# A change to a kernel

A Trainium2 kernel in Tile for eight cores. Each change is traced through the code before it is run; then its result is given, and at the end why.

## The inputs

From the reference program:

~~~python
kernel_name = 'mk_adj_resnorm_d2_adj_r2_282e44'
~~~

The reference program's inputs, by name, type and shape, before any split over the cores:

~~~text
x: bfloat16 [8, 1024, 128]
adj: bfloat16 [1024, 1024]
L0_gnn_W1: bfloat16 [128, 256]
L0_gnn_W2: bfloat16 [256, 512]
L0_gnn_W3: bfloat16 [512, 128]
L1_gnn_Wg0: bfloat16 [128, 128]
L1_gnn_bg0: bfloat16 [128]
L1_gnn_Wg1: bfloat16 [128, 128]
L1_gnn_bg1: bfloat16 [128]
L1_gnn_Wih: bfloat16 [4, 512, 128]
L1_gnn_Whh: bfloat16 [4, 512, 128]
L1_gnn_bih: bfloat16 [4, 512]
L1_gnn_bhh: bfloat16 [4, 512]
~~~

## The kernel

This version passes the check below.

~~~python
from contextlib import ExitStack
import concourse.bass as bass
import concourse.tile as tile
from concourse import mybir
from concourse.replica_groups import get_cc_xor_peer_info
ENG = mybir.EngineType
BF = mybir.dt.bfloat16
F32 = mybir.dt.float32
ACT = mybir.ActivationFunctionType
ALU = mybir.AluOpType
PSUM = bass.MemoryType.PSUM
P = 128
EPS = 1e-5
STREAMS = ((0, 384), (384, 768), (768, 1024))
GATES = (1, 0, 3, 2)
def input_shard_spec():
    return {"x": (("core_a", "core_b", "hbm"), None, None)}
def kernel(tc, ins, outs):
    nc = tc.nc
    out = outs[0]
    x, adj = ins["x"], ins["adj"]
    with (
        tc.tile_pool(name="const", bufs=1) as const,
        tc.tile_pool(name="work", bufs=2) as work,
        tc.tile_pool(name="cell", bufs=4) as cell,
    ):
        ones = const.tile([P, 512], BF, name="ones")
        nc.vector.memset(ones[:], 1.0)
        xs = const.tile([P, 8, P], BF, name="xs")
        nc.scalar.dma_start(out=xs[:], in_=x[0].rearrange("(t p) f -> p t f", p=P))
        w1 = const.tile([P, 256], BF, name="w1")
        nc.scalar.dma_start(out=w1[:], in_=ins["L0_gnn_W1"][:, :])
        at = const.tile([P, 8, 1024], BF, name="at")
        wt = const.tile([P, 8, 1024], BF, name="wt")
        for nt in range(8):
            nc.sync.dma_start_transpose(
                out=at[:, :, nt * P:(nt + 1) * P], in_=adj[nt * P:(nt + 1) * P, :]
            )
        w2 = const.tile([P, 2, 512], BF, name="w2")
        nc.sync.dma_start(out=w2[:], in_=ins["L0_gnn_W2"].rearrange("(k p) h -> p k h", p=P))
        w3 = const.tile([P, 4, P], BF, name="w3")
        nc.sync.dma_start(out=w3[:], in_=ins["L0_gnn_W3"].rearrange("(k p) h -> p k h", p=P))
        wg = []
        for l in range(2):
            t = const.tile([P, P], BF, name=f"wg{l}")
            nc.sync.dma_start(out=t[:], in_=ins[f"L1_gnn_Wg{l}"][:, :])
            wg.append(t)
        bg0 = const.tile([P, P], BF, name="bg0")
        nc.sync.dma_start(out=bg0[:], in_=ins["L1_gnn_bg0"].rearrange("(o h) -> o h", o=1).to_broadcast([P, P]))
        bg1_all = const.tile([P, P], BF, name="bg1_all")
        nc.sync.dma_start(out=bg1_all[:], in_=ins["L1_gnn_bg1"].rearrange("(o h) -> o h", o=1).to_broadcast([P, P]))
        wihT = const.tile([P, 1, 2048], BF, name="wihT")
        whhT = const.tile([P, 1, 1536], BF, name="whhT")
        nc.sync.dma_start_transpose(out=wihT[:], in_=ins["L1_gnn_Wih"].rearrange("s g h -> (s g) h"))
        nc.sync.dma_start_transpose(out=whhT[:], in_=ins["L1_gnn_Whh"][1:4].rearrange("s g h -> (s g) h"))
        bias = const.tile([P, 2048], BF, name="bias")
        nc.gpsimd.memset(bias[:], 0.0)
        nc.sync.dma_start(out=bias[0:1, :], in_=ins["L1_gnn_bih"].rearrange("(o s) g -> o (s g)", o=1))
        nc.sync.dma_start(out=bias[1:2, :], in_=ins["L1_gnn_bhh"].rearrange("(o s) g -> o (s g)", o=1))
        mhalf = const.tile([P, 8], F32, name="mhalf")
        nc.vector.memset(mhalf[:], -0.5)
        frac = const.tile([P, 1], BF, name="frac")
        nc.vector.memset(frac[:], 1.0 / P)
        ident = const.tile([P, P], BF, name="ident")
        nc.gpsimd.memset(ident[:], 1.0)
        nc.gpsimd.affine_select(
            out=ident[:], in_=ident[:], pattern=[[-1, P]], base=0, channel_multiplier=1,
            compare_op=ALU.is_equal, fill=0.0,
        )
        warm = work.tile([P, 1], BF, name="warm")
        nc.scalar.activation(warm[:], ones[:, 0:1], ACT.Sigmoid)
        early = const.tile([P, 2, 2, P], BF, name="early")
        late = const.tile([P, 3, 2, P], BF, name="late")
        mine = [early[:], late[:, 0], late[:, 1], late[:, 2]]
        every = [const.tile([P, 8, 2, 2, P], BF, name="every0")]
        every += [const.tile([P, 8, 2, P], BF, name=f"every{i}") for i in range(1, 4)]
        def centered(t, k, name):
            s = work.tile([P, k], F32, name="s" + name)
            for i in range(0, k, 2):
                nc.vector.tensor_reduce(
                    out=s[:, i:i + 2], in_=t[:, i:i + 2, :], axis=mybir.AxisListType.X, op=ALU.add, negate=True
                )
            nc.vector.tensor_scalar_mul(out=s[:], in0=s[:], scalar1=1.0 / P)
            c = const.tile([P, k, P], BF, name="c" + name)
            nc.gpsimd.tensor_tensor(
                out=c[:], in0=t[:], in1=s[:].rearrange("p (k o) -> p k o", o=1).to_broadcast([P, k, P]), op=ALU.add
            )
            return c
        yb = const.tile([P, 1024], BF, name="yb")
        sq = const.tile([P, 1024], BF, name="sq")
        u0 = const.tile([P, 8, P], BF, name="u0")
        rstd = const.tile([P, 8], F32, name="rstd")
        toss = const.tile([P, 2], F32, name="toss")
        h0T = const.tile([P, 1024], BF, name="h0T")
        u1 = const.tile([P, 8, P], BF, name="u1")
        x1T = const.tile([P, 1024], BF, name="x1T")
        epst = const.tile([P, 1], F32, name="epst")
        nc.vector.memset(epst[:], EPS)
        cmat = const.tile([P, P + 1], BF, name="cmat")
        nc.gpsimd.memset(cmat[:, P:], 1.0 / P)
        nc.gpsimd.tensor_scalar(out=cmat[:, :P], in0=ident[:], scalar1=1.0 / P, scalar2=None, op0=ALU.subtract)
        H = const.tile([P, 1024], BF, name="H")
        last = const.tile([P, 256], BF, name="last")
        psum = ExitStack()
        banks = psum.enter_context(tc.tile_pool(name="banks", bufs=8, space=PSUM))
        if True:
            free = [banks.tile([P, 512], F32, name="bank") for _ in range(8)]
            a2p = [[free.pop(0) for nh in range(2)] for c in range(2)]
            def mm():
                free.append(free.pop(0))
                return free[-1]
            def take():
                return free.pop(0)
            ps = mm()
            for i in range(8):
                nc.tensor.matmul(ps[:], lhsT=ones[:, :P], rhs=ones[:], start=True, stop=True)
            h1 = const.tile([P, 8, 256], BF, name="h1")
            def layer2(i):
                for nh in range(i // 4 + 1):
                    hi = min(i + 1, nh * 4 + 4)
                    for c in range(2):
                        nc.tensor.matmul(
                            a2p[c][nh][:, :hi * P - nh * 512], lhsT=h1[:, i, c * P:(c + 1) * P],
                            rhs=wt[:, i, nh * 512:hi * P], start=i == nh * 4, stop=i == 7, skip_group_check=True,
                        )
                    if nh == i // 4:
                        for mt in range(i):
                            for c in range(2):
                                nc.tensor.matmul(
                                    a2p[c][nh][:, i * P - nh * 512:(i + 1) * P - nh * 512],
                                    lhsT=h1[:, mt, c * P:(c + 1) * P], rhs=wt[:, mt, i * P:(i + 1) * P],
                                    start=False, stop=False, skip_group_check=True,
                                )
            manual = ExitStack()
            manual.enter_context(tc.manual_schedule(engines={ENG.PE, ENG.Activation, ENG.DVE, ENG.Pool, ENG.SP}))
            a1s = [None] * 8
            def layer1(nt):
                ns = slice(nt * P, (nt + 1) * P)
                nc.vector.tensor_tensor(out=wt[:, :, ns], in0=at[:, :, ns], in1=at[:, :, ns], op=ALU.mult)
                ps = mm()
                for mt in range(8):
                    nc.tensor.matmul(ps[:, :P], lhsT=xs[:, mt, :], rhs=wt[:, mt, ns], start=mt == 0, stop=mt == 7)
                a1s[nt] = work.tile([P, P], BF, name="a1")
                nc.scalar.activation(a1s[nt][:], ps[:, :P], ACT.Copy)
            def expand1(nt):
                ps = mm()
                nc.tensor.matmul(ps[:, :256], lhsT=a1s[nt][:], rhs=w1[:], start=True, stop=True)
                nc.scalar.activation(h1[:, nt, :], ps[:, :256], ACT.Relu)
            xT = const.tile([P, 512], BF, name="xT")
            xcT = const.tile([P, 512], BF, name="xcT")
            def turn():
                ps = mm()
                for mt in range(4):
                    nc.tensor.matmul(ps[:, mt * P:(mt + 1) * P], lhsT=xs[:, mt, :], rhs=ident[:], start=True, stop=True)
                nc.scalar.activation(xT[:], ps[:], ACT.Copy)
            def center():
                ps = mm()
                nc.tensor.matmul(ps[:], lhsT=cmat[:, :P], rhs=xT[:], start=True, stop=True)
                nc.scalar.activation(xcT[:], ps[:], ACT.Copy)
            for nt in range(8):
                layer1(nt)
                if nt == 0:
                    turn()
                if nt:
                    expand1(nt - 1)
                if nt == 1:
                    center()
                if nt > 1:
                    layer2(nt - 2)
            expand1(7)
            layer2(6)
            layer2(7)
            xc = centered(xs[:, 4:8, :], 4, "x")
            w3c = centered(w3, 4, "w")
            s3 = const.tile([P, 8, P], BF, name="s3")
            a2 = const.tile([P, 2, 1024], BF, name="a2")
            h2 = const.tile([P, 4, 1024], BF, name="h2")
            def evac_relu(eng, out, ps):
                if eng:
                    nc.vector.tensor_scalar_max(out=out, in0=ps, scalar1=0.0)
                else:
                    nc.scalar.activation(out, ps, ACT.Relu)
            def evac(eng, out, ps):
                if eng:
                    nc.vector.tensor_copy(out=out, in_=ps)
                else:
                    nc.scalar.activation(out, ps, ACT.Copy)
            def hidden(nh, hcs):
                ns = slice(nh * 512, nh * 512 + 512)
                for hc in hcs:
                    ps = mm()
                    for k in range(2):
                        nc.tensor.matmul(ps[:], lhsT=w2[:, k, hc * P:(hc + 1) * P], rhs=a2[:, k, ns], start=k == 0, stop=k == 1)
                    evac_relu(hc % 2, h2[:, hc, ns], ps[:])
            def support(nh):
                ps = mm()
                for q in range(4):
                    nt = nh * 4 + q
                    for k in range(4):
                        nc.tensor.matmul(
                            ps[:, q * P:(q + 1) * P], lhsT=h2[:, k, nt * P:(nt + 1) * P], rhs=w3c[:, k, :],
                            start=k == 0, stop=k == 3,
                        )
                evac(1 - nh, s3[:, nh * 4:nh * 4 + 4, :], ps[:].rearrange("p (a b) -> p a b", a=4))
            def aggregate(pt, lhs, w, lo, hi, mts, start=False):
                for mt in mts:
                    nc.tensor.matmul(
                        pt, lhsT=lhs[:, mt, :], rhs=w[:, mt, lo:hi], start=start and mt == 0, stop=mt == 7,
                        skip_group_check=True,
                    )
            for nh in range(2):
                for c in range(2):
                    evac(c, a2[:, c, nh * 512:nh * 512 + 512], a2p[c][nh][:])
            free += [t for pair in a2p for t in pair]
            hidden(0, range(4))
            hidden(1, range(4))
            support(0)
            support(1)
            nc.scalar.activation(toss[:, 0:1], s3[:, 4, 0:1], ACT.Sqrt, bias=epst[:], scale=0.0)
        yp = [None] * 4
        def third(nh, m0):
            for g in range(2):
                q = nh * 2 + g
                if m0 == 0:
                    yp[q] = mm()[:, :256]
                    for i in range(2 * nh):
                        nc.tensor.matmul(
                            yp[q][:, i * P:i * P + P], lhsT=xc[:, q * 2 + i - 4, :], rhs=ident[:], start=i == 0, stop=False,
                            skip_group_check=True,
                        )
                aggregate(yp[q], s3, wt, q * 256, q * 256 + 256, range(m0, m0 + 4), start=nh == 0)
        def squares(q):
            qs = slice(q * 256, q * 256 + 256)
            nc.scalar.activation(sq[:, qs], yp[q] if q > 1 else yb[:, qs], ACT.Square)
        def plain(eng, q):
            qs = slice(q * 256, q * 256 + 256)
            if q < 2:
                nc.vector.tensor_tensor(out=yb[:, qs], in0=yp[q], in1=xcT[:, qs], op=ALU.add)
            else:
                evac(eng, yb[:, qs], yp[q])
        def scale(nh):
            ts = slice(nh * 4, nh * 4 + 4)
            vp = mm()
            for q in range(4):
                lo = nh * 512 + q * P
                nc.tensor.matmul(vp[:, q:q + 1], lhsT=sq[:, lo:lo + P], rhs=frac[:], start=True, stop=True)
            nc.scalar.activation(rstd[:, ts], vp[:, :4], ACT.Sqrt, bias=epst[:])
            nc.vector.reciprocal(out=rstd[:, ts], in_=rstd[:, ts])
        def first_weights(nh):
            ps = mm()
            for q in range(4):
                lo = nh * 512 + q * P
                nc.tensor.matmul(ps[:, q * P:(q + 1) * P], lhsT=yb[:, lo:lo + P], rhs=wg[0][:], start=True, stop=True)
            for q in range(4):
                nt = nh * 4 + q
                nc.vector.scalar_tensor_tensor(
                    out=u0[:, nt, :], in0=ps[:, q * P:(q + 1) * P], scalar=rstd[:, nt:nt + 1], in1=bg0[:],
                    op0=ALU.mult, op1=ALU.add,
                )
        row = nc.dram_tensor("rstd_row", [1024], F32)
        rstd_all = const.tile([P, 1024], F32, name="rstd_all")
        def residual():
            nc.sync.dma_start(out=row[:].rearrange("(t p) -> p t", p=P), in_=rstd[:])
            nc.sync.dma_start(out=rstd_all[:], in_=row[:].rearrange("(o n) -> o n", o=1).to_broadcast([P, 1024]))
            nc.gpsimd.tensor_tensor(out=x1T[:], in0=yb[:], in1=rstd_all[:], op=ALU.mult)
        third(0, 0)
        third(0, 4)
        plain(1, 0)
        squares(0)
        plain(1, 1)
        squares(1)
        third(1, 0)
        scale(0)
        first_weights(0)
        third(1, 4)
        squares(2)
        squares(3)
        plain(0, 2)
        plain(1, 3)
        hp = [None] * 4
        def first(nh, m0, m1):
            for mt in range(m0, m1):
                for g in range(2):
                    q = nh * 2 + g
                    if mt == 0:
                        hp[q] = mm()[:, :256]
                    aggregate(hp[q], u0, at, q * 256, q * 256 + 256, (mt,), start=True)
        up = [None] * 4
        def rectify(nh):
            for g in range(2):
                q = nh * 2 + g
                evac_relu(g, h0T[:, q * 256:q * 256 + 256], hp[q])
        def second_weights(nh):
            for g in range(2):
                q = nh * 2 + g
                up[q] = mm()
                for i in range(2):
                    nt = q * 2 + i
                    nc.tensor.matmul(
                        up[q][:, i * P:i * P + P], lhsT=h0T[:, nt * P:(nt + 1) * P], rhs=wg[1][:], start=True, stop=True
                    )
                nc.vector.tensor_tensor(
                    out=u1[:, q * 2:q * 2 + 2, :], in0=up[q][:, :256].rearrange("p (a b) -> p a b", a=2),
                    in1=bg1_all[:].rearrange("p (o h) -> p o h", o=1).to_broadcast([P, 2, P]), op=ALU.add,
                )
        first(0, 0, 4)
        scale(1)
        first_weights(1)
        residual()
        nc.scalar.activation(toss[:, 1:2], rstd[:, 4:5], ACT.Sigmoid)
        first(1, 0, 4)
        first(0, 4, 8)
        rectify(0)
        first(1, 4, 7)
        second_weights(0)
        first(1, 7, 8)
        rectify(1)
        sp = [None] * 3
        def second(i, m0):
            lo, hi = STREAMS[i]
            if m0 == 0:
                sp[i] = take() if i == 2 else mm()
            aggregate(sp[i][:, :hi - lo], u1, at, lo, hi, range(m0, m0 + 4), start=m0 == 0)
        def settle(i, eng):
            lo, hi = STREAMS[i]
            evac_relu(eng, H[:, lo:hi], sp[i][:, :hi - lo])
        slots = [(1, 0, q * 256, 256, {}) for q in range(4)]
        for p in (2, 3, 4):
            parts = STREAMS if p > 2 else [(q * 256, q * 256 + 256) for q in range(4)]
            states = [{} for _ in parts]
            slots += [(p, t, lo // p, hi // p - lo // p, st) for t in range(p) for (lo, hi), st in zip(parts, states)]
        last_slot = len(slots) - 1
        gate = [None] * len(slots)
        held = [None] * len(slots)
        tmp = [{} for _ in slots]
        def columns(i):
            p, t, w0, nw, _ = slots[i]
            return H[:, p * w0 + t:p * w0 + t + p * (nw - 1) + 1:p]
        def biases(i, first=True):
            p, t, w0, nw, _ = slots[i]
            if p == 1:
                held[i] = pair = [take() for _ in range(2)]
                view = pair[0].rearrange("p (a b) -> p a b", a=2)
                gate[i] = ([None, view[:, 0, :], view[:, 1, :], pair[1][:, :256]], view)
            else:
                held[i] = [take()]
                view = held[i][0].rearrange("p (a b) -> p a b", a=4)[:, :, :nw]
                gate[i] = ([view[:, s, :] for s in range(4)], view[:, 0 if t else 1:3, :])
            if first:
                for s in (0, 1, 2, 3)[t == 0:]:
                    bias_of(i, s)
        def bias_of(i, s):
            p, t, w0, nw, _ = slots[i]
            col = (p - 1) * 512 + GATES[s] * P
            nc.tensor.matmul(
                gate[i][0][s], lhsT=bias[:, col:col + P], rhs=ones[:, :nw], start=s == (t == 0) or (p == 1 and s == 3),
                stop=False, skip_group_check=True,
            )
        def inputs(i):
            p, t, w0, nw, _ = slots[i]
            late = held[i] is None
            if late:
                biases(i, False)
            for s in (0, 1, 2, 3)[t == 0:]:
                if late:
                    bias_of(i, s)
                col = (p - 1) * 512 + GATES[s] * P
                nc.tensor.matmul(
                    gate[i][0][s], lhsT=wihT[:, 0, col:col + P], rhs=columns(i), start=False, stop=t == 0,
                    skip_group_check=True,
                )
        def carried(i):
            p, t, w0, nw, st = slots[i]
            if t:
                for s in range(4):
                    col = (p - 2) * 512 + GATES[s] * P
                    nc.tensor.matmul(
                        gate[i][0][s], lhsT=whhT[:, 0, col:col + P], rhs=st["h"], start=False, stop=True,
                        skip_group_check=True,
                    )
        PARTED = 3
        def gates(i, before=None):
            p, t, w0, nw, _ = slots[i]
            sg = tmp[i]["sg"] = cell.tile([P, 3, 256], BF, name="sg")
            gg = tmp[i]["gg"] = cell.tile([P, 256], BF, name="gg")
            first = 0 if t else 1
            most = 2 if p >= PARTED else 3
            nc.scalar.activation(sg[:, first:most, :nw], gate[i][1][:, :most - first, :], ACT.Sigmoid)
            if before is not None:
                squash(before)
            nc.scalar.activation(gg[:, :nw], gate[i][0][3], ACT.Tanh)
            if most == 3:
                free.extend(held[i])
        def output_gate(i):
            p, t, w0, nw, _ = slots[i]
            if p >= PARTED:
                nc.scalar.activation(tmp[i]["sg"][:, 2, :nw], gate[i][0][2], ACT.Sigmoid)
                free.extend(held[i])
        def products(i):
            p, t, w0, nw, st = slots[i]
            sg, gg = tmp[i]["sg"], tmp[i]["gg"]
            c = tmp[i]["c"] = cell.tile([P, 256], BF, name="c")
            if t:
                fc = tmp[i]["fc"] = cell.tile([P, 256], BF, name="fc")
                ig = tmp[i]["ig"] = cell.tile([P, 256], BF, name="ig")
                nc.vector.tensor_tensor(out=fc[:, :nw], in0=sg[:, 0, :nw], in1=st["c"], op=ALU.mult)
                nc.vector.tensor_tensor(out=ig[:, :nw], in0=sg[:, 1, :nw], in1=gg[:, :nw], op=ALU.mult)
            else:
                nc.vector.tensor_tensor(out=c[:, :nw], in0=sg[:, 1, :nw], in1=gg[:, :nw], op=ALU.mult)
            st["c"] = c[:, :nw]
        def total(i):
            p, t, w0, nw, st = slots[i]
            if t:
                fc, ig = tmp[i]["fc"], tmp[i]["ig"]
                nc.vector.tensor_tensor(out=tmp[i]["c"][:, :nw], in0=fc[:, :nw], in1=ig[:, :nw], op=ALU.add)
        def squash(i):
            nw = slots[i][3]
            tmp[i]["tc"] = cell.tile([P, 256], BF, name="tc_")
            nc.scalar.activation(tmp[i]["tc"][:, :nw], tmp[i]["c"][:, :nw], ACT.Tanh)
        def output(i):
            p, t, w0, nw, st = slots[i]
            if t < p - 1:
                h = cell.tile([P, 256], BF, name="h")
                st["h"] = dst = h[:, :nw]
            else:
                dst = last[:, w0:w0 + nw] if p == 4 else columns(i)
            nc.vector.tensor_tensor(out=dst, in0=tmp[i]["sg"][:, 2, :nw], in1=tmp[i]["tc"][:, :nw], op=ALU.mult)
        zs, msq, fin, mvs = [None] * 3, [None] * 3, [None] * 6, [None] * 6
        def group(t, g):
            v = t[:].rearrange("p (a j q) -> p a q j", a=2, q=4)
            return v[:, :, 2, :] if g == 2 else v[:, g, 0:2, :]
        def quads(t, half):
            return t[:, half * 512:half * 512 + 512].rearrange("p (j q) -> p q j", q=4)
        def add_first(g):
            zs[g] = z = cell.tile([P, 2, 2, P], BF, name="z")
            nc.gpsimd.tensor_tensor(out=z[:, 0], in0=group(H, g), in1=group(x1T, g), op=ALU.add)
        def square_first(g):
            z = zs[g]
            nc.gpsimd.tensor_tensor(out=z[:, 1], in0=z[:, 0], in1=z[:, 0], op=ALU.mult)
        PARTS = ((0, 0), (96, 0), (160, 32))
        def spans(g):
            return [(w, 96) for w, _ in PARTS] if g == 2 else [(0, P), (P, P)]
        def rows_first(g):
            z = zs[g][:, 0].rearrange("p b c -> p (b c)")
            fin[g] = take()
            for r, (w, k) in enumerate(spans(g)):
                nc.tensor.matmul(
                    fin[g][:k, r * (P + 1):(r + 1) * (P + 1)], lhsT=z[:, w:w + k], rhs=cmat[:], start=True, stop=True
                )
        def squares_first(g):
            z = zs[g][:, 1].rearrange("p b c -> p (b c)")
            msq[g] = take() if g == 2 else fin[g][:, 500:]
            for r, (w, k) in enumerate(spans(g)):
                nc.tensor.matmul(
                    msq[g][:k, r:r + 1], lhsT=z[:, w:w + k], rhs=cmat[:, P:], start=True, stop=True
                )
        def row_view(g):
            return fin[g][:, :3 * (P + 1)].rearrange("p (r c) -> p r c", r=3)
        def variance_first(g):
            mvs[g] = cell.tile([P, 4], F32, name="mv")
            k, n = (96, 3) if g == 2 else (P, 2)
            mv, mean = mvs[g][:k, :n], row_view(g)[:k, :n, P]
            nc.vector.tensor_copy(out=mv, in_=mean)
            yield
            nc.vector.tensor_tensor(out=mv, in0=mv, in1=mean, op=ALU.mult)
            yield
            nc.vector.scalar_tensor_tensor(
                out=mv, in0=msq[g][:k, :n], scalar=EPS, in1=mv, op0=ALU.add, op1=ALU.subtract
            )
            yield
        def power(i, k):
            mv = mvs[i][:P if i < 2 else 96, :k]
            nc.gpsimd.tensor_tensor(out=mv, in0=mv, in1=mhalf[:P if i < 2 else 96, :k], op=ALU.pow)
        def scale_first(g, r):
            nc.vector.tensor_scalar_mul(out=early[:, g, r], in0=row_view(g)[:, r, :P], scalar1=mvs[g][:, r:r + 1])
            if r:
                free.append(fin[g])
        def scale_third(last_part):
            if last_part:
                nc.scalar.activation(late[:96, 2, 0, :], row_view(2)[:96, 2, :P], ACT.Copy, scale=mvs[2][:96, 2:3])
            else:
                nc.vector.tensor_tensor(
                    out=late[:96, 0:2, 0, :], in0=row_view(2)[:96, 0:2, :P],
                    in1=mvs[2][:96, :2].rearrange("p (a o) -> p a o", o=1).to_broadcast([96, 2, P]), op=ALU.mult,
                )
        def prepare(k):
            fin[3 + k] = take()
            nc.vector.memset(fin[3 + k][:96, P:P + 1], (P * EPS) ** 0.5)
        def rows_last(k):
            w, ps = PARTS[k][0], fin[3 + k]
            nc.tensor.matmul(ps[:96, :P], lhsT=x1T[:, 4 * w + 3:4 * (w + 96):4], rhs=cmat[:, :P], start=True, stop=False)
            nc.tensor.matmul(ps[:96, :P], lhsT=last[:, w:w + 96], rhs=cmat[:, :P], start=False, stop=True)
        def variance_last(k):
            mvs[3 + k] = cell.tile([P, 4], F32, name="mv")
            sq = cell.tile([P, P + 1], BF, name="sq")
            nc.scalar.activation(
                sq[:96], fin[3 + k][:96, :P + 1], ACT.Square, scale=P ** -0.5, accum_out=mvs[3 + k][:96, 0:1]
            )
        def scale_last(k):
            nc.vector.tensor_scalar_mul(out=late[:96, k, 1, :], in0=fin[3 + k][:96, :P], scalar1=mvs[3 + k][:96, 0:1])
        def late_piece(k, lo, hi):
            w = PARTS[k][0]
            to = out.rearrange("r (w q) f -> w r q f", q=4)[w + lo:w + hi, :, 2:4]
            return late[lo:hi, k], every[1 + k][lo:hi], to
        def early_piece(half):
            return early[:, half], every[0][:, :, half], early_out[half]
        early_out = [out[:, h * 512:h * 512 + 512].rearrange("r (w q) f -> w r q f", q=4)[:, :, 0:2] for h in range(2)]
        PIECES = [early_piece(0), early_piece(1), late_piece(0, 0, 48), late_piece(0, 48, 96),
                  late_piece(1, 0, 48), late_piece(1, 48, 96), late_piece(2, 32, 96)]
        LOCAL = len(PIECES)
        def keep_early():
            nc.sync.dma_start(out=out[0].rearrange("(h w q) f -> w h q f", h=2, q=4)[:, :, 0:2], in_=early[:])
        def keep_late():
            nc.sync.dma_start(
                out=out[0, :768].rearrange("(k w q) f -> w k q f", k=2, q=4)[:, :, 2:4], in_=late[:96, 0:2]
            )
        def fetch(n):
            _, there, to = PIECES[n]
            cc.wait_inc(cc.sems[n], 80, acquire=[there[:, 1:8]])
            nc.sync.dma_start(out=to[:, 1:8], in_=there[:, 1:8])
        def send(pieces, engines=(ENG.Pool,), then=None):
            for arm in tc.SwitchCoreId(list(engines)):
                rk = arm.logical % 8
                if rk == 0:
                    if 0 in pieces:
                        cc.wait_entry_barrier(synchronizes=[t[:] for t in every])
                    if then:
                        then()
                    continue
                peer = get_cc_xor_peer_info(arm.logical, rk, node_id_4=arm.node_id_4)
                for n in pieces:
                    here, there, _ = PIECES[n]
                    cc.remote_dma(
                        there[:, rk], here, remote_sem=cc.sems[n], pid=peer.peer_pid,
                        routing_id=peer.peer_routing_id, dma_engine_mask=peer.peer_dma_mask, local_sem=cc.sems[LOCAL],
                    )
                if len(PIECES) - 1 in pieces:
                    cc.wait_inc(
                        cc.sems[LOCAL], len(PIECES) * bin(peer.peer_dma_mask).count("1"),
                        acquire_for_writing=[early[:], late[:]], block_collective=True,
                    )
        def fetch_late():
            for n in (2, 3, 4, 5, 6):
                fetch(n)
            nc.sync.dma_start(out=PIECES[6][2][:, 0], in_=PIECES[6][0])
        biases(0)
        second(0, 0)
        second_weights(1)
        second(1, 0)
        second(0, 4)
        settle(0, 1)
        second(1, 4)
        settle(1, 0)
        inputs(0)
        inputs(1)
        inputs(2)
        second(2, 0)
        second(2, 4)
        v = [variance_first(g) for g in range(3)]
        final = ExitStack()
        order = [0, 1, 2, 4, 3, 5, 6, 8, 7] + list(range(9, len(slots)))
        sooner = {10: [12, 13, 14], 11: [15], 12: [16, 17], 19: [21, 22, 23], 20: [24], 21: [25, 26]}
        behind = {1: [4], 2: [3], 4: [5], 3: [6, 8], 5: [9], 6: [7], 8: [10], 7: [11],
                  10: [12], 11: [13], 12: [14], 13: [15], 14: [16, 17], 15: [18], 16: [19], 17: [20],
                  19: [21], 20: [22], 21: [23], 22: [24], 23: [25, 26], 24: [27], 25: [28], 26: [29], 27: [30], 28: [31],
                  29: [32]}
        first = ()
        between = ()
        ready = set()
        def carry(i):
            if i not in ready:
                ready.add(i)
                carried(i)
        for n, i in enumerate(order):
            carry(i)
            gates(i, order[n - 1] if i in between else None)
            products(i)
            if i == 31:
                next(v[2])
                power(2, 3)
            if i == last_slot:
                rows_last(0)
            vs = {24: v[0], 26: v[1], 30: v[2]}.get(i)
            if i:
                if i not in between:
                    squash(order[n - 1])
                output_gate(i)
                if i == last_slot:
                    variance_last(0)
                    power(3, 1)
                if vs:
                    next(vs)
                if i in first:
                    total(i)
                output(order[n - 1])
                if vs and i < 30:
                    next(vs)
            if i not in first:
                total(i)
            if i == 1:
                settle(2, 1)
                free.extend(sp[2:])
            if i == 30:
                next(vs)
                carry(order[n + 1])
                squares_first(2)
            elif vs:
                next(vs)
            if i in (26, 28):
                scale_first((i - 26) // 2, 0)
                scale_first((i - 26) // 2, 1)
            if i in (30, 31):
                prepare(i - 30)
                if i == 31:
                    prepare(2)
            if i in behind:
                carry(order[n + 1])
            for j in sooner.get(i, ()):
                biases(j)
            for j in behind.get(i, ()):
                inputs(j)
            if i == 20:
                cc = final.enter_context(
                    tc.collective(replica_groups=[list(range(8))], shared_outs=[t[:] for t in every], sems=8)
                )
                add_first(0)
                square_first(0)
            if i == 21:
                add_first(1)
                square_first(1)
            if i == 23:
                rows_first(0)
                squares_first(0)
            if i == 24:
                power(0, 2)
                rows_first(1)
            if i == 25:
                squares_first(1)
            if i == 26:
                power(1, 2)
            if i == 26:
                send([0], (ENG.Pool, ENG.SP), lambda: fetch(0))
                add_first(2)
            if i == 27:
                square_first(2)
            if i == 28:
                keep_early()
                send([1], (ENG.Pool, ENG.SP), lambda: fetch(1))
            if i == 29:
                rows_first(2)
            if i == 32:
                rows_last(1)
        squash(last_slot)
        variance_last(1)
        power(4, 1)
        scale_third(False)
        output(last_slot)
        rows_last(2)
        scale_third(True)
        scale_last(0)
        send([2, 3])
        variance_last(2)
        power(5, 1)
        scale_last(1)
        keep_late()
        send([4, 5])
        scale_last(2)
        send([6], (ENG.Pool, ENG.SP), fetch_late)
        final.close()
        manual.close()
        psum.close()
~~~

## The check

Each version is built for the chip and then run in the instruction-level simulator with its race detector on. The run must end, and the outputs must be finite and agree with the reference within bounds. A version can fail by a data race, a semaphore race, a deadlock, NaN or inf, wrong values, a read of memory that it has not written, or a refusal by the build. The simulator fills memory that was never written with NaN and refuses most reads of bytes that still belong to an earlier tile. Tile gives a tile its slot at its first write; tiles of one tag take their slots in the order in which the code first writes them, while other ready work may be reordered; a deadlock over slots is found when the kernel is built. The race detector takes semaphore waits and drains, with what follows from them, as order. Queue order serves between TensorE's matmuls and transposes, except in the row-tile case below; on another engine it does not order a compute instruction's write after an earlier compute instruction's read, whatever the distance. It also counts as data races, when nothing orders them, two engines on one PSUM bank and 32-partition quadrant, reads included; two matmuls from different row tiles of one tiling mode into one bank and quadrant; and two Pool instructions in which different Q7 cores both read or both write the same 16 partitions, the cores being counted from each operand's start partition. A wait on an engine's compute instruction covers its earlier compute instructions. Most reads of SBUF or PSUM bytes last written under another tensor's name are refused, padding included.

## Change 1, to the kernel above

~~~diff
--- before.py
+++ after.py
@@ -606,9 +606,8 @@
                 squares_first(2)
             elif vs:
                 next(vs)
-            if i in (26, 28):
-                scale_first((i - 26) // 2, 0)
-                scale_first((i - 26) // 2, 1)
+            if i in (26, 27, 28, 29):
+                scale_first((i - 26) // 2, i % 2)
             if i in (30, 31):
                 prepare(i - 30)
                 if i == 31:
~~~

### Trace

1. The only hunk replaces the two `scale_first` calls at i = 26 and i = 28 by one call at each of i = 26, 27, 28, 29, as `scale_first((i - 26) // 2, i % 2)`. It touches `early` (four [P, P] quarters), PSUM tiles `fin[0]` and `fin[1]`, `mvs[0]` and `mvs[1]`, and the moment when `free.append(fin[g])` runs. No semaphore, tag or shape is altered.

2. Arguments by hand. i = 26 gives (0, 0); 27 gives (0, 1); 28 gives (1, 0); 29 gives (1, 1). Each quarter `early[:, g, r]` is still written exactly once, with the same operands as before. `order` ends in `list(range(9, len(slots)))`, so 26 to 29 run in ascending order.

3. Does the later `free.append` empty the bank list, so that `free.pop(0)` fails at build time?
   - Eight banks are free after the layer-2 accumulators return. `biases(0)`, `inputs(1)`, `inputs(2)` and `second(2, 0)` take 2 + 2 + 2 + 1, leaving 1.
   - Slots 0 and 1 return 2 each and `sp[2]` returns 1, giving 6; slot 4 takes one, giving 5. The two-for-two and one-for-one exchanges keep it near 5 until slot 9 returns one, giving 6.
   - After slot 10: 7 − 3 = 4. After 11: 4. After 12: 3. After 13, 14: 4, 5. Slots 15 to 17 hold 5. After 18: 6. After 19: 4. After 20: 4. After 21: 3. After 22: 4. After 23: 5, less `fin[0]`, 4. After 24: 5, less slot 27 and `fin[1]`, 3. After 25: 3.
   - Changed part: 26 returns one (4), slot 29 takes one (3). 27 returns its bank and `fin[0]` (5), slot 30 takes one (4). 28 returns one (5), slot 31 takes one (4). 29 returns its bank and `fin[1]` (6), slot 32 and `fin[2]` leave 4.
   The list never empties, and after 29 the count is what it was before the change.

4. Are `fin[g]` and `mvs[g]` still good at the later reads? `fin[0]` is not back in `free` until after `scale_first(0, 1)` is issued, so no slot can take it earlier. `mvs[0]` comes from tag "mv" with four buffers in `cell`; `mvs[1]` and `mvs[2]` are the next tiles of that tag (i = 26, 30), so none of the four slots is reused by 29. `power(1, 2)` is issued at 26, before the scaling at 28 and 29.

5. Who reads `early`, and when?
   - At i = 26, after the scaling line, comes `send([0], (ENG.Pool, ENG.SP), lambda: fetch(0))`. `PIECES[0]` is `early_piece(0)`, whose source is `early[:, 0]`: shape [P, 2, P], both r = 0 and r = 1.
   - At this point only `early[:, 0, 0]` has been written. `early[:, 0, 1]` is written at i = 27, later in the program.
   - `early` is a `const` tile with no memset; its only writer is the `out=early[:, g, r]` line of `scale_first`. Nothing else fills the second half.
   So on each of the seven peers `cc.remote_dma(there[:, rk], here, ...)` reads 128 columns per partition that no instruction has written. A dependency on a write that comes later in the program cannot make an earlier read wait for it.

6. The same at i = 28. Scaling writes `early[:, 1, 0]`. Then `keep_early()` reads `in_=early[:]` and `send([1], ...)` reads `early[:, 1]`, both including `early[:, 1, 1]`, written only at 29. Core 0's own DMA to `out` therefore also takes unwritten bytes.

7. Is a later write in conflict as well? The remote DMA of piece 0 signals `cc.sems[LOCAL]`, and the wait with `acquire_for_writing=[early[:], late[:]]` comes only in the last `send([6], ...)`. The write at 27 precedes that wait, so it may race with the outgoing read. Whether the builder orders or refuses that write is not printed; it stands second.

8. Ranking. The unwritten source quarter is read on every schedule, at the first `send`, before the write of 27 is even traced. NaN in `out` would follow from it, and the race of step 7 only arises from the later write. The forecast is a failure by a read of memory never written, with a race or NaN as the less likely label.

Verdict before the run: it reads memory that it has not written, or goes out of bounds (chance of passing: 2 in 100).

### Result

The version read memory that it had not written, or went out of bounds.

~~~text
concourse.bass_interp.WorkerFailure: Worker process crashed during simulation: 2 (exit code 1), 3 (exit code 1), 4 (exit code 1), 5 (exit code 1), 6 (exit code 1), 7 (exit code 1), 8 (exit code 1)
Worker 2 raised RuntimeError: Attempt to read data for sbuf tensor early_148 (id: 24) accessed memory that's partially uninitialized
(The other workers' errors are in this exception's `raised`, and on stderr.)
~~~

## Trying a fix

Steps 5 and 6 found it: the early_148 of Worker 2's line is the tile early, sent at 26 and 28, before 27 and 29 fill its quarters r = 1. Each send, and keep_early(), must follow its half's second scaling; moving them leaves the changed lines intact.

~~~diff
--- before.py
+++ after.py
@@ -639,12 +639,11 @@
                 power(1, 2)
             if i == 26:
-                send([0], (ENG.Pool, ENG.SP), lambda: fetch(0))
                 add_first(2)
             if i == 27:
+                send([0], (ENG.Pool, ENG.SP), lambda: fetch(0))
                 square_first(2)
-            if i == 28:
+            if i == 29:
                 keep_early()
                 send([1], (ENG.Pool, ENG.SP), lambda: fetch(1))
-            if i == 29:
                 rows_first(2)
             if i == 32:
~~~

Both quarters of a half are now written before its send, and all four before keep_early(), so the reads gain real writers and the race of step 7 loses its late write. Pool's order becomes add_first(2), send([0]), square_first(2), which closes no cycle: neither operation depends on the send. The bank count of step 3 is unchanged. The remaining risk is a second fault that the crash hid. Chance of passing: 93 in 100.

The patched version passed the check.

The patched version passed, so both sends and `keep_early()` now read quarters already written; it was not run on a chip. This cures the fault and keeps the spread scaling whole. Given up is one trip of lead: `send([0])` leaves at 27 instead of 26, `keep_early()` and `send([1])` at 29 instead of 28. The two moves were tested only together. No other send needs mending.

## Why change 1 failed

The rule is the check's refusal of never-written bytes; the order comes from the code, since a read traced first cannot depend on a later write. In the original kernel, both `scale_first` calls of a half stood before its send in the same trip. A chip would be harmed too (not run): nothing makes the send wait for the second quarter, so stale SBUF bytes can reach `out`.

The trace in hindsight. The forecast was right, and step 5 decided it. Of the rest, the bank counts of step 3 recount to 3 after 25, then 3, 4, 4 and 4 after 26 to 29. Step 6's reads at 28 follow from the code, but the run stopped without showing them. Step 7's doubt, a write at 27 against an outgoing read, stays open in the failing version; the patched version does not have it, since no half of `early` is written after the send that reads it (`early[:, 1]` is written at 28 and 29, both times after the send of `early[:, 0]` and before its own send).

To carry over. When a change spreads the writes of a buffer over loop trips, list each later reader's full slice and check that every part has been written before that reader is issued.
